# A change to a kernel

A Trainium2 kernel in raw Bass. Each change is traced through the code before it is run; then its result is given, and at the end why.

## The inputs

From the reference program:

~~~python
kernel_name = 'mk_adj_resnorm_d2_adj_r2_b2a982'
~~~

The reference program's inputs, by name, type and shape:

~~~text
x: float32 [64, 128, 384]
adj: bool [64, 128, 128]
L0_gnn_Wq: float32 [384, 384]
L0_gnn_bq: float32 [384]
L0_gnn_Wk: float32 [384, 384]
L0_gnn_bk: float32 [384]
L0_gnn_Wv: float32 [384, 384]
L0_gnn_bv: float32 [384]
L0_gnn_Wf: float32 [384, 384]
L0_gnn_bf: float32 [384]
L1_gnn_W: float32 [12, 384, 32]
L1_gnn_b: float32 [32]
L1_gnn_w_src: float32 [12, 32, 1]
L1_gnn_w_dst: float32 [12, 32, 1]
L1_gnn_H_w: float32 [384, 384]
L1_gnn_H_b: float32 [384]
~~~

## The kernel

This version passes the check below. Parts that the changes do not touch are left out, as marked.

~~~python
import math
from contextlib import ExitStack
import concourse.bass as bass
from concourse import mybir
F32 = mybir.dt.float32
F32R = mybir.dt.float32r
BF16 = mybir.dt.bfloat16
F16 = mybir.dt.float16
U8 = mybir.dt.uint8
ALU = mybir.AluOpType
ACT = mybir.ActivationFunctionType
AX = mybir.AxisListType
GRAPHS, N, D = 64, 128, 384
PAIRS = GRAPHS // 2
C = D // 128
H0 = 6
E0 = D // H0
H1 = 12
E1 = D // H1
# ... lines 20 to 25 stand in the diff
DONE_BY_DMA = 16
SMALL = 5
class Signal:
    def __init__(self, sem, stage, unit, back=0):
        self.sem, self.stage, self.unit, self.back = sem, stage, unit, back
class Turn:
# ... lines 32 to 37 left out
    def count(self, step, turns):
        turns -= self.behind
        if not self.loop:
            self.counts.add((turns, step.unit, step.back))
            return max(min(self.t + turns, PAIRS) * step.unit - step.back, 0)
        return self.registers[turns, step.unit, step.back]
    def now(self, step):
        return self.count(step, 1 - step.stage)
    def prev(self, step):
        return self.count(step, -step.stage)
# ... lines 48 to 52 left out
    def late(self, stage, function, *which):
        if self.runs(stage, 1):
            self.behind = 1
            function(*which)
            self.behind = 0
    def starts(self, stage):
        return not self.loop and self.pair(stage) == 0
# ... lines 60 to 92 left out
def two_layer_graph_attention(nc, x, x_t, adj, weights, biases, row_biases, out):
    with ExitStack() as ctx:
        def sb(name, shape, dt=F32):
            return ctx.enter_context(nc.sbuf_tensor(name, shape, dt))
        def signal(name, stage, unit=2):
            return Signal(ctx.enter_context(nc.semaphore(name)), stage, unit)
        def pair_of(name, stage):
            sem = ctx.enter_context(nc.semaphore(name))
            return [Signal(sem, stage, 2, 1 - g) for g in range(2)]
        w_hi = {n: sb(f"{n}_hi", [128, C, D], F32R) for n in WEIGHTS}
        w_lo = {n: sb(f"{n}_lo", [128, C, D], F32R) for n in WEIGHTS}
        column = {n: sb(f"{n}_col", [128, C]) for n in ("bq", "bk", "bv")}
        rows = {n: sb(f"{n}_rows", [128, size]) for n, size in
                (("b1", E1), ("w_sd", 2 * D))}
        ident = sb("ident", [128, 128])
        ident_bf = sb("ident_bf", [128, 128], BF16)
# ... lines 109 to 114 stand in the diff
        xt_hi = sb("xt_hi", [128, C, 2 * N], F32R)
        xt_lo = sb("xt_lo", [128, C, 2 * N], F32R)
        x_raw = sb("x_raw", [128, 2, D])
        adj0 = sb("adj0", [128, 2, N], U8)
# ... lines 119 to 121 left out
        q_hi = sb("q_hi", [128, C, 2 * N], F32R)
        q_lo = sb("q_lo", [128, C, 2 * N], F32R)
        k_hi = sb("k_hi", [128, C, 2 * N], F32R)
        k_lo = sb("k_lo", [128, C, 2 * N], F32R)
# ... lines 126 to 129 left out
        p0t_hi = sb("p0t_hi", [128, 2, H0 * N], F16)
        p0t_lo = sb("p0t_lo", [128, 2, H0 * N], F16)
        ctx_rcp = sb("ctx_rcp", [128, 2, H0])
        ctx_n = sb("ctx_n", [128, 2, D])
        ctx_hi = sb("ctx_hi", [128, 2, C, N], F32R)
        ctx_lo = sb("ctx_lo", [128, 2, C, N], F32R)
# ... lines 136 to 138 left out
        rstd = sb("rstd", [128, 2, 1])
        shift0 = sb("shift0", [128, 2, 1])
        x1 = sb("x1", [128, 2, D])
        x1_kept = sb("x1_kept", [128, 2, D])
# ... lines 143 to 149 stand in the diff
        sd_res = sb("sd_res", [128, 2, 2, H1])
        sd_parts = sb("sd_parts", [128, 2, 2, 64], BF16)
        sd_t = sb("sd_t", [128, 2, N], BF16)
        dst_row = sb("dst_row", [128, 2, H1, N], BF16)
        z = sb("z", [128, 2, H1 * N])
        z_max = sb("z_max", [128, 2, H1])
        p1_hi = sb("p1_hi", [128, 2, DMA_HEADS * N], F16)
        p1_lo = sb("p1_lo", [128, 2, DMA_HEADS * N], F16)
        p1t_hi = sb("p1t_hi", [128, 2, H1 * N], F16)
        p1t_lo = sb("p1t_lo", [128, 2, H1 * N], F16)
        f_rcp = sb("f_rcp", [128, 2, H1])
# ... lines 161 to 174 left out
        zp = ctx.enter_context(nc.psum_tensor("zp", [128, 3, 512], F32))
        fp = ctx.enter_context(nc.psum_tensor("fp", [128, 512], F32))
        w_loaded = {n: signal(f"{n}_loaded", 0, 1) for n in WEIGHTS}
        w_hi_ready = {n: signal(f"{n}_hi_ready", 0, 1) for n in WEIGHTS}
        w_lo_ready = {n: signal(f"{n}_lo_ready", 0, 1) for n in WEIGHTS}
        small_loaded = signal("small_loaded", 0, 1)
# ... lines 181 to 186 stand in the diff
        ones_ready = signal("ones_ready", 0, 1)
        heads_ready = signal("heads_ready", 0, 1)
        flat_ready = signal("flat_ready", 0, 1)
        consts_ready = signal("consts_ready", 0, 1)
        fills_ready = signal("fills_ready", 0, 1)
        passed = ctx.enter_context(nc.semaphore("passed"))
        xt_loaded = signal("xt_loaded", -1, DONE_BY_DMA)
        x_loaded = signal("x_loaded", -1, DONE_BY_DMA)
        adj0_loaded = signal("adj0_loaded", -1, DONE_BY_DMA)
        xt_split = signal("xt_split", -1)
        xt_hi_made = signal("xt_hi_made", -1)
        adj1_loaded = signal("adj1_loaded", 0, DONE_BY_DMA)
        mask0_ready = signal("mask0_ready", 0)
        qk_mm = [signal(f"qk_mm{j}", 0) for j in range(C)]
        qk_hi = [signal(f"qk_hi{j}", 0) for j in range(C)]
        qk_lo = [signal(f"qk_lo{j}", 0) for j in range(C)]
        sc_mm, sc_masked = pair_of("sc_mm", 0), pair_of("sc_masked", 0)
        sc_min, sc_exp = pair_of("sc_min", 0), pair_of("sc_exp", 0)
        v_mm, v_r = pair_of("v_mm", 0), pair_of("v_r", 0)
        v_done = [pair_of(f"v_done{i}", 0) for i in range(3)]
        pt_mm = [pair_of(f"pt_mm{k}", 0) for k in range(2)]
        pt_hi = [pair_of(f"pt_hi{k}", 0) for k in range(2)]
        pt_lo = [pair_of(f"pt_lo{k}", 0) for k in range(2)]
        ctx_mm, ctx_inv, ctx_ready = pair_of("ctx_mm", 0), pair_of("ctx_inv", 0), pair_of("ctx_ready", 0)
        ct_mm, ct_hi, ct_lo = pair_of("ct_mm", 0), pair_of("ct_hi", 0), pair_of("ct_lo", 0)
        pr_mm, y_ready, y_stats = pair_of("pr_mm", 0), pair_of("y_ready", 0), pair_of("y_stats", 0)
        y_mom, y_var, y_rstd = pair_of("y_mom", 0), pair_of("y_var", 0), pair_of("y_rstd", 0)
        x1_ready = pair_of("x1_ready", 0)
# ... lines 215 to 223 stand in the diff
        sdt_mm, sd_copied = signal("sdt_mm", 1), signal("sd_copied", 1)
        dst_flat = [signal(f"dst_flat{g}", 1, DONE_BY_DMA) for g in range(2)]
        z_mm, z_maxed = pair_of("z_mm", 1), pair_of("z_maxed", 1)
        z_copied, z_leaky = pair_of("z_copied", 1), pair_of("z_leaky", 1)
        z_sub, z_exp = pair_of("z_sub", 1), pair_of("z_exp", 1)
        w1_hi, w1_lo = pair_of("w1_hi", 1), pair_of("w1_lo", 1)
        wt_turned = [signal(f"wt_turned{g}", 1, 2 * DONE_BY_DMA) for g in range(2)]
        wt_mm, wt_hi, wt_lo = pair_of("wt_mm", 2), pair_of("wt_hi", 2), pair_of("wt_lo", 2)
        f_mm, f_inv, f_norm = pair_of("f_mm", 2), pair_of("f_inv", 2), pair_of("f_norm", 2)
        f_min, f_exp = pair_of("f_min", 2), pair_of("f_exp", 2)
        f_elu, f_diff, f_gated = pair_of("f_elu", 2), pair_of("f_diff", 2), pair_of("f_gated", 2)
        y2_ready, y2_stats, y2_mom = pair_of("y2_ready", 2), pair_of("y2_stats", 2), pair_of("y2_mom", 2)
        y2_var, y2_rstd, out_ready = pair_of("y2_var", 2), pair_of("y2_rstd", 2), pair_of("out_ready", 2)
        stored = [signal(f"stored{g}", 2, DONE_BY_DMA) for g in range(2)]
        norm0_shift, norm1_shift = pair_of("norm0_shift", 0), pair_of("norm1_shift", 2)
        readers = {"sdt": sd_copied}
        for j in range(C):
            readers[f"qk{j}"] = qk_lo[j]
        for g in range(2):
            readers.update({f"v{g}": v_r[g], f"h{g}": h_raw[g], f"g{g}": g_tanh[g], f"pr{g}": y_ready[g],
                            f"sc{g}": sc_masked[g], f"z{g}": z_leaky[g], f"ctx{g}": ctx_ready[g],
                            f"f{g}": f_norm[g], f"x1t{g}": x1t_l[g], f"ct{g}": ct_lo[g]})
            readers[f"wt{g}"] = wt_lo[g]
            readers.update({f"pt{g}{half}": pt_lo[half][g] for half in range(2)})
        def lin_bank(user):
            return lin[bank_of(user)]
        def tp_bank(user):
            return tp[bank_of(user)]
        staging = {"Wq": z[:, 0, 0:C * D], "Wk": z[:, 1, 0:C * D],
                   "Wv": p0[:, :, :].rearrange("p g n -> p (g n)")[:, 0:C * D],
                   "Wf": prod[:, :, :].rearrange("p g n -> p (g n)")[:, 0:C * D],
                   "W1": p1t_lo[:, :, :].rearrange("p g n -> p (g n)").bitcast(F32)[:, 0:C * D]}
        staging["Hw"] = staging["Wq"]
# ... lines 257 to 262 left out
        def _(sp):
            for i, n in enumerate(("bf", "Hb")):
                sp.dma_start(bias_row[:, i, :], row_biases[n].unsqueeze(0)).then_inc(bias_row_loaded.sem, 16)
            for n in ("Wq", "Wk", "Wv"):
                sp.dma_start(staging[n], weights[n]).then_inc(w_loaded[n].sem, 16)
            def other_loads():
                for n in ("bq", "bk", "bv"):
                    sp.dma_start(column[n][:, :], biases[n]).then_inc(small_loaded.sem, 16)
                for n in ("Wf", "W1"):
                    sp.dma_start(staging[n], weights[n]).then_inc(w_loaded[n].sem, 16)
                for n in rows:
                    sp.dma_start(rows[n][:, :], row_biases[n].partition_broadcast(128)).then_inc(small_loaded.sem, 16)
                sp.wait_ge(w_lo_ready["Wq"].sem, 1)
                sp.dma_start(staging["Hw"], weights["Hw"]).then_inc(w_loaded["Hw"].sem, 16)
                sp.wait_ge(bias_split.sem, 6)
                sp.dma_start(bias_rows[0:3, :, :], bias_parts[0:1, :, :, :]).then_inc(bias_loaded.sem, 16)
            def body(turn):
# ... lines 280 to 296 left out
                def targets_flat():
                    sp.wait_ge(sd_copied.sem, now(sd_copied))
                    turn.apart()
                    for g in range(2):
                        sp.wait_ge(z_mm[g].sem, prev(z_mm[g]))
                        turn.apart()
                        sp.dma_start(dst_row[3 * H1:3 * H1 + 3, g, :, :],
                                     sd_t[64:64 + 3 * H1, g, :]).then_inc(dst_flat[g].sem, 16)
# ... lines 305 to 343 left out
        def _(pe):
            def product(bank, left_hi, left_lo, right_hi, right_lo, opens=True):
                passes = [(left_hi, right_hi), (left_hi, right_lo), (left_lo, right_hi)]
                for k in range(C):
                    for i, (a, b) in enumerate(passes):
                        last = pe.matmul(bank, a(k), b(k), start=(opens and k == 0 and i == 0),
# ... lines 350 to 355 left out
            def body(turn):
# ... lines 357 to 361 left out
                def queries_keys(j):
# ... lines 363 to 368 left out
                    for i, n in enumerate(("Wq", "Wk")):
                        last = product(bank[:, 2 * N * i:2 * N * (i + 1)],
# ... lines 371 to 373 left out
                    last.then_inc(qk_mm[j].sem, 2)
                def x1_transposes(g):
# ... lines 376 to 378 left out
                    for k in range(C):
                        last = pe.transpose(bank[:, 128 * k:128 * (k + 1)], x1[:, g, 128 * k:128 * (k + 1)], ident[:, :])
                    last.then_inc(x1t_mm[g].sem, 1)
                def bias_product(bank, i):
                    pe.matmul(bank[:, 0:D], ones_bf[:, :], bias_rows[:, i, :], start=True, stop=False)
                def hidden(g):
                    bank_free(LIN_USERS, f"h{g}")
                    pe.wait_ge(x1t_l[g].sem, now(x1t_l[g]))
                    if turn.starts(1):
                        pe.wait_ge(w_lo_ready["W1"].sem, 1)
                    rows_product(lin_bank(f"h{g}"), lambda k: x1t_hi[:, g, k, :], lambda k: x1t_lo[:, g, k, :],
                                 "W1", True).then_inc(h_mm[g].sem, 1)
                def values(g):
# ... lines 392 to 395 left out
                    rows_product(lin_bank(f"v{g}"), lambda k: xt_hi[:, k, N * g:N * (g + 1)],
                                 lambda k: xt_lo[:, k, N * g:N * (g + 1)], "Wv", True).then_inc(v_mm[g].sem, 1)
                def gate_rows(g):
                    bank_free(LIN_USERS, f"g{g}")
                    pe.wait_ge(x1t_l[g].sem, now(x1t_l[g]))
                    if turn.starts(1):
                        pe.wait_ge(w_lo_ready["Hw"].sem, 1)
                    bias_product(lin_bank(f"g{g}"), 1)
                    rows_product(lin_bank(f"g{g}"), lambda k: x1t_hi[:, g, k, :], lambda k: x1t_lo[:, g, k, :],
                                 "Hw", False).then_inc(g_mm[g].sem, 1)
                def source_target_transposes():
                    pe.wait_ge(sd_3.sem, now(sd_3))
                    bank_free(TP_USERS, "sdt")
                    for g in range(2):
                        last = pe.transpose(tp_bank("sdt")[:, :].bitcast(BF16)[:, N * g:N * (g + 1)],
                                            sd_parts[:, g, :, :].rearrange("p a b -> p (a b)"), ident_bf[:, :])
                    last.then_inc(sdt_mm.sem, 2)
                def values_bias():
                    pe.wait_ge(w_lo_ready["Wf"].sem, 1)
# ... lines 415 to 423 stand in the diff
                    own = slice(N * g, N * (g + 1))
                    for j in range(C):
                        for i, (q, k) in enumerate(((q_hi, k_hi), (q_hi, k_lo), (q_lo, k_hi))):
                            for half in range(2):
                                p = slice(64 * half, 64 * half + 64)
                                last = pe.matmul(zp[:, half, N * j:N * (j + 1)], q[p, j, own], k[p, j, own],
                                                 start=(j == 0 and i == 0), stop=(i == 2), skip_group_check=True)
                    last.then_inc(sc_mm[g].sem, 1)
                def weights0_transposes(g, half):
# ... lines 433 to 435 left out
                    for i in range(3):
                        c = N * (3 * half + i)
                        last = pe.transpose(bank[:, N * i:N * (i + 1)], p0[:, g, c:c + N], ident[:, :])
                    last.then_inc(pt_mm[half][g].sem, 1)
# ... lines 440 to 445 stand in the diff
                        if h % 3 == 0:
                            pe.wait_ge(pt_lo[h // 3][g].sem, now(pt_lo[h // 3][g]))
                        head = 2 * (h % 3) + h // 3
                        o = fp[:, (E0 + 1) * head:(E0 + 1) * (head + 1)]
                        hi, lo = p0t_hi[:, g, N * h:N * (h + 1)], p0t_lo[:, g, N * h:N * (h + 1)]
                        for i in range(3):
                            pe.matmul(o, hi, v_part[i][:, g, head, :], start=(h == 0 and i == 0), stop=False,
                                      skip_group_check=True)
                        for i in range(2):
                            last = pe.matmul(o, lo, v_part[i][:, g, head, :], start=False, stop=(i == 1),
                                             skip_group_check=True)
                    last.then_inc(ctx_mm[g].sem, 1)
                def context_transposes(g):
# ... lines 459 to 461 left out
                    for k in range(C):
                        last = pe.transpose(bank[:, 128 * k:128 * (k + 1)], ctx_n[:, g, 128 * k:128 * (k + 1)], ident[:, :])
                    last.then_inc(ct_mm[g].sem, 1)
                def project(g):
# ... lines 466 to 469 left out
                    bias_product(lin_bank(f"pr{g}"), 0)
                    rows_product(lin_bank(f"pr{g}"), lambda k: ctx_hi[:, g, k, :], lambda k: ctx_lo[:, g, k, :],
                                 "Wf", False).then_inc(pr_mm[g].sem, 1)
                def attention1(g):
# ... lines 474 to 478 left out
                    m = mask1[:, g:g + 1, :].to_broadcast([128, 4, N])
# ... lines 480 to 483 left out
                    for b in range(3):
                        last = pe.matmul(zp[:, b, :], sd_t[:, g, :], flat_rows[:, 512 * b:512 * (b + 1)],
                                         start=False, stop=True)
                    last.then_inc(z_mm[g].sem, 1)
                def weights1_transposes(g):
# ... lines 489 to 491 left out
                    for i in range(PE_HEADS):
                        last = pe.transpose(bank[:, N * i:N * (i + 1)], z[:, g, N * i:N * (i + 1)], ident[:, :])
                    last.then_inc(wt_mm[g].sem, 1)
# ... lines 495 to 513 stand in the diff
                turn.late(2, attend1, 0, 2)
                turn.late(1, hidden, 1)
                turn.late(0, weights0_transposes, 0, 1)
                turn.late(0, weights0_transposes, 0, 0)
# ... lines 518 to 548 left out
        def _(act):
            def weight_high(n):
                act.wait_ge(w_loaded[n].sem, 16)
# ... lines 552 to 556 left out
            def other_weights():
                act.wait_ge(small_loaded.sem, 16 * SMALL)
                act.activation(column["bq"][:, :], column["bq"][:, :], ACT.Copy, scale=-SCALE0).then_inc(bq_ready.sem, 1)
                act.wait_ge(bq_ready.sem, 1)
                act.activation(x1t_hi[:, 0, :, :], column["bv"][:, :].unsqueeze(2).to_broadcast([128, C, N]),
                               ACT.Copy).then_inc(bv_ready.sem, 1)
                for n in ("Wf", "W1", "Hw"):
                    weight_high(n)
                act.wait_ge(heads_ready.sem, 4)
                for g in range(2):
                    act.activation(dst_row[0:36, g, :, :], row_head[:, :].unsqueeze(2).to_broadcast([36, H1, N]),
                                   ACT.Copy).then_inc(flat_ready.sem, 1)
            def body(turn):
                now, prev = turn.now, turn.prev
                def queries_keys(j):
                    act.wait_ge(qk_mm[j].sem, now(qk_mm[j]))
                    act.wait_ge(sc_mm[1].sem, prev(sc_mm[1]))
                    bank = lin_bank(f"qk{j}")
# ... lines 575 to 577 left out
                def x1_high(g):
                    act.wait_ge(x1t_mm[g].sem, now(x1t_mm[g]))
                    act.wait_ge(g_mm[g].sem, prev(g_mm[g]))
                    act.wait_ge(h_mm[g].sem, prev(h_mm[g]))
                    act.activation(x1t_hi[:, g, :, :].rearrange("p c n -> p (c n)"), tp_bank(f"x1t{g}")[:, 0:D],
                                   ACT.Copy).then_inc(x1t_h[g].sem, 1)
                def hidden_tanh(g):
                    act.wait_ge(h_mm[g].sem, now(h_mm[g]))
                    act.wait_ge(sd_prod[g].sem, prev(sd_prod[g]))
                    act.activation(th[:, g, :], lin_bank(f"h{g}")[:, 0:D], ACT.Tanh).then_inc(h_tanh[g].sem, 1)
                def hidden_part1(g):
                    act.wait_ge(h_raw[g].sem, now(h_raw[g]))
# ... lines 590 to 599 stand in the diff
                    act.activation(v_part[0][:, g, :, 0:E0],
                                   lin_bank(f"v{g}")[:, 0:D].rearrange("p (a e) -> p a e", a=H0),
                                   ACT.Copy).then_inc(v_done[0][g].sem, 1)
                def value_part2(g):
                    act.wait_ge(v_r[g].sem, now(v_r[g]))
                    act.activation(v_part[1][:, g, :, 0:E0], v_res[:, g, :].rearrange("p (a e) -> p a e", a=H0),
                                   ACT.Copy).then_inc(v_done[1][g].sem, 1)
                def source_target_copy():
# ... lines 608 to 611 left out
                    act.activation(sd_t[:, :, :].rearrange("p g n -> p (g n)"),
                                   tp_bank("sdt")[:, :].bitcast(BF16)[:, 0:2 * N], ACT.Copy)\
                        .then_inc(sd_copied.sem, 2)
                def gate_tanh(g):
                    act.wait_ge(g_mm[g].sem, now(g_mm[g]))
                    act.wait_ge(f_gated[g].sem, now(f_gated[g]))
                    act.activation(gate[:, g, :], lin_bank(f"g{g}")[:, 0:D], ACT.Tanh, scale=0.5)\
                        .then_inc(g_tanh[g].sem, 1)
                def gate_quarter(g):
                    act.wait_ge(g_tanh[g].sem, now(g_tanh[g]))
                    act.activation(gate[:, g, :], gate[:, g, :], ACT.Copy, bias=0.25, scale=0.25)\
                        .then_inc(g_plus[g].sem, 1)
                def scores_exp(g):
                    act.wait_ge(sc_min[g].sem, now(sc_min[g]))
                    for h in range(H0):
                        last = act.activation(p0[:, g, N * h:N * (h + 1)], p0[:, g, N * h:N * (h + 1)], ACT.Exp,
                                              bias=p0_min[:, g, h:h + 1], scale=-1.0)
                    last.then_inc(sc_exp[g].sem, 1)
                def z_copy(g):
# ... lines 631 to 633 left out
                    act.activation(z[:, g, :], zp[:, :, :].rearrange("p b n -> p (b n)"), ACT.Copy)\
                        .then_inc(z_copied[g].sem, 1)
                def weights0_high(g, half):
                    act.wait_ge(pt_mm[half][g].sem, now(pt_mm[half][g]))
                    act.wait_ge(ctx_mm[g].sem, prev(ctx_mm[g]))
                    act.activation(p0t_hi[:, g, 3 * N * half:3 * N * (half + 1)], tp_bank(f"pt{g}{half}")[:, 0:3 * N],
                                   ACT.Copy, scale=PSCALE).then_inc(pt_hi[half][g].sem, 1)
                def context_high(g):
                    act.wait_ge(ct_mm[g].sem, now(ct_mm[g]))
                    act.wait_ge(pr_mm[g].sem, prev(pr_mm[g]))
                    act.activation(ctx_hi[:, g, :, :].rearrange("p c n -> p (c n)"), tp_bank(f"ct{g}")[:, 0:D],
                                   ACT.Copy).then_inc(ct_hi[g].sem, 1)
# ... lines 646 to 654 left out
                def weights1_high(g):
                    act.wait_ge(z_exp[g].sem, now(z_exp[g]))
                    act.wait_ge(wt_turned[g].sem, prev(wt_turned[g]))
                    act.activation(p1_hi[:, g, :], z[:, g, PE_HEADS * N:], ACT.Copy).then_inc(w1_hi[g].sem, 1)
                def turned1_high(g):
                    act.wait_ge(wt_mm[g].sem, now(wt_mm[g]))
                    act.wait_ge(f_mm[g].sem, prev(f_mm[g]))
                    act.activation(p1t_hi[:, g, 0:PE_HEADS * N], tp_bank(f"wt{g}")[:, :], ACT.Copy)\
# ... lines 663 to 671 left out
                def next_x_high():
                    act.wait_ge(xt_loaded.sem, now(xt_loaded))
                    for j in range(C):
# ... lines 675 to 677 left out
                    act.activation(xt_hi[:, :, :].rearrange("p c n -> p (c n)"),
                                   xt_raw[:, :, :].rearrange("p c n -> p (c n)"), ACT.Copy).then_inc(xt_hi_made.sem, 2)
# ... lines 680 to 684 left out
                turn.step(0, queries_keys, 0)
                turn.late(1, gate_tanh, 0)
                turn.late(0, context_high, 0)
                turn.late(1, z_copy, 0)
# ... lines 689 to 698 stand in the diff
                turn.late(0, norm0, 0)
                turn.late(1, weights1_high, 0)
                turn.step(0, queries_keys, 2)
                turn.step(1, x1_high, 0)
# ... lines 703 to 720 left out
                turn.late(1, gate_quarter, 1)
                turn.step(2, elu_exp, 0)
            turns(act, passed, body, other_weights)
        @block.vector
# ... lines 725 to 730 stand in the diff
            dve.memset(sd_parts[:, :, 1, 3 * H1:], 0.0)
            dve.memset(ones_bf[:, :], 1.0)
            dve.memset(bias_rows[:, :, :], 0.0)
            dve.memset(dst_row[:, :, :, :], 0.0)
            dve.memset(log_scale[:, :], math.log(PSCALE))
            dve.memset(half_neg[:, :], -0.5).then_inc(fills_ready.sem, 1)
            def weight_low(n):
                dve.wait_ge(w_hi_ready[n].sem, 1)
                hi, lo = (w[n][:, :, :].rearrange("p c d -> p (c d)") for w in (w_hi, w_lo))
                if n == "Wq":
                    low = dve.scalar_tensor_tensor(out=lo, in0=staging[n], scalar=-SCALE0, in1=hi.bitcast(F32),
                                                   op0=ALU.mult, op1=ALU.subtract)
                else:
                    low = dve.tensor_tensor(lo, staging[n], hi.bitcast(F32), ALU.subtract)
                low.then_inc(w_lo_ready[n].sem, 1)
            for n in ("Wq", "Wk", "Wv"):
                weight_low(n)
            dve.wait_ge(fills_ready.sem, 1)
            def other_weights():
                dve.wait_ge(small_loaded.sem, 16 * SMALL)
                dve.wait_ge(bias_row_loaded.sem, 32)
                dve.wait_ge(bq_ready.sem, 1)
# ... lines 753 to 759 stand in the diff
                def queries_keys(j):
                    dve.wait_ge(qk_hi[j].sem, now(qk_hi[j]))
                    dve.wait_ge(sc_mm[1].sem, prev(sc_mm[1]))
                    bank = lin_bank(f"qk{j}")
                    dve.scalar_tensor_tensor(out=q_lo[:, j, :], in0=bank[:, 0:2 * N],
                                             scalar=column["bq"][:, j:j + 1], in1=q_hi[:, j, :].bitcast(F32),
                                             op0=ALU.add, op1=ALU.subtract)
                    dve.scalar_tensor_tensor(out=k_lo[:, j, :], in0=bank[:, 2 * N:4 * N],
                                             scalar=column["bk"][:, j:j + 1], in1=k_hi[:, j, :].bitcast(F32),
                                             op0=ALU.add, op1=ALU.subtract).then_inc(qk_lo[j].sem, 2)
                def x1_low(g):
                    dve.wait_ge(x1t_h[g].sem, now(x1t_h[g]))
                    dve.wait_ge(g_mm[g].sem, prev(g_mm[g]))
                    dve.wait_ge(h_mm[g].sem, prev(h_mm[g]))
                    dve.tensor_tensor(x1t_lo[:, g, :, :].rearrange("p c n -> p (c n)"), tp_bank(f"x1t{g}")[:, 0:D],
                                      x1t_hi[:, g, :, :].rearrange("p c n -> p (c n)").bitcast(F32), ALU.subtract)\
                        .then_inc(x1t_l[g].sem, 1)
                def value_residue(g):
                    dve.wait_ge(v_done[0][g].sem, now(v_done[0][g]))
                    dve.wait_ge(v_done[2][g].sem, prev(v_done[2][g]))
                    dve.tensor_tensor(v_res[:, g, :].rearrange("p (a e) -> p a e", a=H0),
                                      lin_bank(f"v{g}")[:, 0:D].rearrange("p (a e) -> p a e", a=H0),
# ... lines 782 to 792 stand in the diff
                                      AX.X, ALU.add).then_inc(sd_sum[g].sem, 1)
                def source_target_part1():
                    dve.wait_ge(sd_sum[0].sem, now(sd_sum[0]))
                    dve.wait_ge(sd_sum[1].sem, now(sd_sum[1]))
                    dve.wait_ge(sdt_mm.sem, prev(sdt_mm))
                    dve.tensor_copy(sd_parts[:, :, :, 0:H1], sd[:, :, :, :]).then_inc(sd_1.sem, 2)
                def source_target_residue():
                    dve.wait_ge(sd_1.sem, now(sd_1))
                    dve.tensor_tensor(sd_res[:, :, :, :], sd[:, :, :, :], sd_parts[:, :, :, 0:H1], ALU.subtract)\
                        .then_inc(sd_r.sem, 2)
                def source_target_part2():
                    dve.wait_ge(sd_r.sem, now(sd_r))
                    dve.tensor_copy(sd_parts[:, :, :, H1:2 * H1], sd_res[:, :, :, :]).then_inc(sd_2.sem, 2)
                def source_target_part3():
                    dve.wait_ge(sd_2.sem, now(sd_2))
                    dve.tensor_tensor(sd_parts[:, :, :, 2 * H1:3 * H1], sd_res[:, :, :, :],
                                      sd_parts[:, :, :, H1:2 * H1], ALU.subtract).then_inc(sd_3.sem, 2)
                def bias_row_parts():
                    dve.wait_ge(bv_mm.sem, 1)
                    dve.tensor_tensor(bias_row[:, 0, :], bias_row[:, 0, :], fp[0:1, 0:D], ALU.add).then_inc(bias_split.sem, 1)
# ... lines 813 to 815 left out
                    dve.tensor_tensor(bias_res[:, :, :], bias_row[:, :, :], bias_parts[:, 0, :, :], ALU.subtract)\
                        .then_inc(bias_split.sem, 1)
                    dve.wait_ge(bias_split.sem, 3)
                    dve.tensor_copy(bias_parts[:, 1, :, :], bias_res[:, :, :]).then_inc(bias_split.sem, 1)
                    dve.wait_ge(bias_split.sem, 4)
                    dve.tensor_tensor(bias_res[:, :, :], bias_res[:, :, :], bias_parts[:, 1, :, :], ALU.subtract)\
# ... lines 822 to 830 stand in the diff
                        dve.wait_ge(pt_mm[half][g].sem, prev(pt_mm[half][g]))
                    dve.tensor_tensor(p0[:, g, :].rearrange("p (b a n) -> p b a n", b=2, a=C),
                                      zp[:, 0:2, 0:C * N].rearrange("p b (a n) -> p b a n", a=C),
                                      mask0[:, g:g + 1, :].unsqueeze(1).to_broadcast([128, 2, C, N]), ALU.add)\
                        .then_inc(sc_masked[g].sem, 1)
                def scores_min(g):
                    dve.wait_ge(sc_masked[g].sem, now(sc_masked[g]))
                    dve.wait_ge(sc_exp[g].sem, prev(sc_exp[g]))
                    dve.tensor_reduce(p0_min[:, g, :], p0[:, g, :].rearrange("p (h n) -> p h n", h=H0), AX.X, ALU.min)\
                        .then_inc(sc_min[g].sem, 1)
                def weights0_low(g, half):
# ... lines 842 to 845 left out
                    dve.scalar_tensor_tensor(out=p0t_lo[:, g, c], in0=bank[:, 0:3 * N], scalar=PSCALE,
                                             in1=p0t_hi[:, g, c], op0=ALU.mult, op1=ALU.subtract)\
                        .then_inc(pt_lo[half][g].sem, 1)
                def context_inverse(g):
                    dve.wait_ge(ctx_mm[g].sem, now(ctx_mm[g]))
                    s = fp[:, 0:H0 * (E0 + 1)].rearrange("p (a e) -> p a e", a=H0)
                    dve.reciprocal(ctx_rcp[:, g, :].unsqueeze(2), s[:, :, E0:]).then_inc(ctx_inv[g].sem, 1)
                def context_norm(g):
                    dve.wait_ge(ctx_inv[g].sem, now(ctx_inv[g]))
                    s = fp[:, 0:H0 * (E0 + 1)].rearrange("p (a e) -> p a e", a=H0)
                    dve.tensor_tensor(ctx_n[:, g, :].rearrange("p (a e) -> p a e", a=H0), s[:, :, 0:E0],
                                      ctx_rcp[:, g, :].unsqueeze(2).to_broadcast([128, H0, E0]), ALU.mult)\
                        .then_inc(ctx_ready[g].sem, 1)
                def context_low(g):
                    dve.wait_ge(ct_hi[g].sem, now(ct_hi[g]))
                    dve.wait_ge(pr_mm[g].sem, prev(pr_mm[g]))
                    dve.tensor_tensor(ctx_lo[:, g, :, :].rearrange("p c n -> p (c n)"), tp_bank(f"ct{g}")[:, 0:D],
                                      ctx_hi[:, g, :, :].rearrange("p c n -> p (c n)").bitcast(F32), ALU.subtract)\
                        .then_inc(ct_lo[g].sem, 1)
                def add_residual(g):
# ... lines 866 to 868 left out
                    dve.tensor_tensor(y[:, g, :], lin_bank(f"pr{g}")[:, 0:D], x_raw[:, g, :], ALU.add).then_inc(y_ready[g].sem, 1)
# ... lines 870 to 876 left out
                def variance0(g):
                    dve.wait_ge(y_mom[g].sem, now(y_mom[g]))
                    dve.tensor_scalar(rstd[:, g, :], moments[:, g, 1:2], EPS, None, ALU.add).then_inc(y_var[g].sem, 1)
                def shift_norm0(g):
                    dve.wait_ge(y_rstd[g].sem, now(y_rstd[g]))
                    dve.wait_ge(x1_ready[g].sem, prev(x1_ready[g]))
                    dve.tensor_scalar(shift0[:, g, :], moments[:, g, 0:1], rstd[:, g, :], -1.0, ALU.mult, ALU.mult)\
                        .then_inc(norm0_shift[g].sem, 1)
                def z_leak(g):
                    dve.wait_ge(z_copied[g].sem, now(z_copied[g]))
                    dve.scalar_tensor_tensor(out=z[:, g, :], in0=zp[:, :, :].rearrange("p b n -> p (b n)"), scalar=0.2,
                                             in1=z[:, g, :], op0=ALU.mult, op1=ALU.max).then_inc(z_leaky[g].sem, 1)
                def z_maxima(g):
                    dve.wait_ge(z_leaky[g].sem, now(z_leaky[g]))
                    dve.wait_ge(z_sub[g].sem, prev(z_sub[g]))
                    dve.tensor_reduce(z_max[:, g, :], z[:, g, :].rearrange("p (a n) -> p a n", a=H1),
                                      AX.X, ALU.max).then_inc(z_maxed[g].sem, 1)
                def turned1_low(g):
                    dve.wait_ge(wt_hi[g].sem, now(wt_hi[g]))
                    dve.wait_ge(f_mm[g].sem, prev(f_mm[g]))
                    dve.tensor_tensor(p1t_lo[:, g, 0:PE_HEADS * N], tp_bank(f"wt{g}")[:, :],
                                      p1t_hi[:, g, 0:PE_HEADS * N], ALU.subtract).then_inc(wt_lo[g].sem, 1)
                def features_inverse(g):
                    dve.wait_ge(f_mm[g].sem, now(f_mm[g]))
                    s = fp[:, 0:H1 * (E1 + 1)].rearrange("p (a e) -> p a e", a=H1)
                    dve.reciprocal(f_rcp[:, g, :].unsqueeze(2), s[:, :, E1:]).then_inc(f_inv[g].sem, 1)
                def features_norm(g):
# ... lines 904 to 912 stand in the diff
                    dve.tensor_scalar(f_neg[:, g, :], f[:, g, :], 0.0, None, ALU.min).then_inc(f_min[g].sem, 1)
                def elu(g):
                    dve.wait_ge(f_exp[g].sem, now(f_exp[g]))
                    dve.scalar_tensor_tensor(out=f[:, g, :], in0=f_neg[:, g, :], scalar=-1.0, in1=f[:, g, :],
                                             op0=ALU.add, op1=ALU.max).then_inc(f_elu[g].sem, 1)
# ... lines 918 to 924 left out
                def variance1(g):
                    dve.wait_ge(y2_mom[g].sem, now(y2_mom[g]))
                    dve.tensor_scalar(rstd2[:, g, :], moments2[:, g, 1:2], EPS / 4, None, ALU.add)\
                        .then_inc(y2_var[g].sem, 1)
                def shift_norm1(g):
                    dve.wait_ge(y2_rstd[g].sem, now(y2_rstd[g]))
                    dve.wait_ge(out_ready[g].sem, prev(out_ready[g]))
                    dve.tensor_scalar(shift1[:, g, :], moments2[:, g, 0:1], rstd2[:, g, :], -1.0, ALU.mult, ALU.mult)\
# ... lines 933 to 996 left out
        def _(pool):
# ... lines 998 to 1004 left out
            for part in range(3):
                pool.wait_ge(heads_ready.sem, 1 + part)
                pool.affine_select(out=row_head[:, :], in_=row_head[:, :], compare_op=ALU.not_equal, fill=1.0,
                                   base=-H1 * part, pattern=[[-1, H1]], channel_multiplier=1)\
# ... lines 1009 to 1013 left out
            def body(turn):
                now, prev = turn.now, turn.prev
                def mask0_bias():
# ... lines 1017 to 1019 left out
                    pool.tensor_scalar(mask0[:, :, :], adj0[:, :, :], -1.0, -MASKED, ALU.add, ALU.mult)\
                        .then_inc(mask0_ready.sem, 2)
                def mask1_bias():
# ... lines 1023 to 1025 left out
                    pool.tensor_scalar(mask1[:, :, :], adj1[:, :, :], -1.0, MASKED, ALU.add, ALU.mult)\
                        .then_inc(mask1_ready.sem, 2)
                def source_target_products(g):
                    pool.wait_ge(h_tanh[g].sem, now(h_tanh[g]))
                    pool.wait_ge(sd_sum[g].sem, prev(sd_sum[g]))
                    pool.tensor_tensor(prod[:, g, :].rearrange("p (s d) -> p s d", s=2),
# ... lines 1032 to 1047 stand in the diff
                                       v_part[1][:, g, :, 0:E0], ALU.subtract).then_inc(v_done[2][g].sem, 1)
                def next_x_low():
                    pool.wait_ge(xt_hi_made.sem, now(xt_hi_made))
                    pool.tensor_tensor(xt_lo[:, :, :].rearrange("p c n -> p (c n)"),
                                       xt_raw[:, :, :].rearrange("p c n -> p (c n)"),
                                       xt_hi[:, :, :].rearrange("p c n -> p (c n)").bitcast(F32), ALU.subtract)\
# ... lines 1054 to 1060 left out
                def z_subtract(g):
                    pool.wait_ge(z_maxed[g].sem, now(z_maxed[g]))
                    zs = z[:, g, :].rearrange("p (a n) -> p a n", a=H1)
                    pool.tensor_tensor(zs, zs, z_max[:, g, :].unsqueeze(2).to_broadcast([128, H1, N]), ALU.subtract)\
                        .then_inc(z_sub[g].sem, 1)
                def weights1_low(g):
                    pool.wait_ge(w1_hi[g].sem, now(w1_hi[g]))
                    pool.wait_ge(wt_turned[g].sem, prev(wt_turned[g]))
                    pool.tensor_tensor(p1_lo[:, g, :], z[:, g, PE_HEADS * N:], p1_hi[:, g, :], ALU.subtract).then_inc(w1_lo[g].sem, 1)
                def features_difference(g):
                    pool.wait_ge(f_elu[g].sem, now(f_elu[g]))
                    pool.wait_ge(x1_copied[g].sem, prev(x1_copied[g]))
                    pool.tensor_tensor(f[:, g, :], f[:, g, :], x1_kept[:, g, :], ALU.subtract).then_inc(f_diff[g].sem, 1)
                def gated_features(g):
                    pool.wait_ge(f_diff[g].sem, now(f_diff[g]))
                    pool.wait_ge(g_plus[g].sem, prev(g_plus[g]))
                    pool.tensor_tensor(f[:, g, :], f[:, g, :], gate[:, g, :], ALU.mult).then_inc(f_gated[g].sem, 1)
                def mix(g):
                    pool.wait_ge(f_gated[g].sem, now(f_gated[g]))
                    pool.wait_ge(x1_copied[g].sem, prev(x1_copied[g]))
                    pool.wait_ge(out_ready[g].sem, prev(out_ready[g]))
                    pool.tensor_tensor(y2[:, g, :], f[:, g, :], x1_kept[:, g, :], ALU.add).then_inc(y2_ready[g].sem, 1)
                turn.late(2, features_difference, 1)
# ... lines 1084 to 1096 stand in the diff
                turn.late(2, deviation1, 1)
                turn.late(0, deviation0, 1)
                turn.step(0, value_part3, 0)
                turn.late(1, weights1_low, 1)
# ... lines 1101 to 1108 left out
def kernel(x, adj, L0_gnn_Wq, L0_gnn_bq, L0_gnn_Wk, L0_gnn_bk, L0_gnn_Wv, L0_gnn_bv, L0_gnn_Wf, L0_gnn_bf,
# ... lines 1110 to 1119 left out
    def chunked(a):
        return np.asarray(a).reshape(C, 128, D).transpose(1, 0, 2).reshape(128, C * D)
    x, adj = np.asarray(x), np.asarray(adj)
    x_d = given("x", x)
    x_t = given("x_t", x.reshape(PAIRS, 2 * N, C, 128).transpose(0, 3, 2, 1))
    adj_d = given("adj", adj)
    weights = {
# ... lines 1127 to 1129 left out
        "Wf": given("Wf", chunked(L0_gnn_Wf)),
        "W1": given("W1", chunked(np.asarray(L1_gnn_W).transpose(1, 0, 2).reshape(D, D))),
        "Hw": given("Hw", chunked(np.asarray(L1_gnn_H_w).T)),
# ... lines 1133 to 1145 left out
~~~

## The check

Each version is built for the chip and then run in the instruction-level simulator with its race detector on. The run must end, and the outputs must be finite and agree with the reference within bounds. A version can fail by a data race, a semaphore race, a deadlock, NaN or inf, wrong values, a read of memory that it has not written, or a refusal by the build. The simulator fills memory that was never written with NaN and refuses most reads of bytes that still belong to an earlier tile.

## Change 1, to the kernel above

~~~diff
--- before.py
+++ after.py
@@ -20,6 +20,9 @@
 EPS = 1e-5
 SCALE0 = float(E0) ** -0.5
 MASKED = 9e15
+HALF_TOP = 16384.0
+X1_TOP = 20.0
+assert X1_TOP ** 2 > D
 PSCALE = 16384.0
 PE_HEADS, DMA_HEADS = 4, 8
 WEIGHTS = ("Wq", "Wk", "Wv", "Wf", "W1", "Hw")
@@ -109,6 +112,10 @@
         row_head = sb("row_head", [36, H1], BF16)
         half_neg = sb("half_neg", [128, 1])
         log_scale = sb("log_scale", [128, 1])
+        w1_max = sb("w1_max", [128, 1], BF16)
+        b1_max = sb("b1_max", [128, 1])
+        h_unit = sb("h_unit", [128, 1])
+        h_scale = sb("h_scale", [128, 1])
         bias_rows = sb("bias_rows", [128, 2, D], BF16)
         ones_bf = sb("ones_bf", [128, 128], BF16)
         xt_raw = sb("xt_raw", [128, C, 2 * N])
@@ -143,7 +150,7 @@
         x1t_hi = sb("x1t_hi", [128, 2, C, N], F32R)
         x1t_lo = sb("x1t_lo", [128, 2, C, N], F32R)
         th = sb("th", [128, 2, D])
-        h_part = [sb(f"h_part{i}", [128, 2, H1, E1 + 1], BF16) for i in range(3)]
+        h_part = [sb(f"h_part{i}", [128, 2, H1, E1 + 1], F16) for i in range(2)]
         h_res = sb("h_res", [128, 2, D])
         prod = sb("prod", [128, 2, 2 * D])
         sd = sb("sd", [128, 2, 2, H1])
@@ -181,6 +188,9 @@
         bv_ready = signal("bv_ready", 0, 1)
         bq_ready = signal("bq_ready", 0, 1)
         bv_mm = signal("bv_mm", 0, 1)
+        tops_found = signal("tops_found", 0, 1)
+        top_mm = signal("top_mm", 0, 1)
+        unit_made = signal("unit_made", 0, 1)
         bias_row_loaded = signal("bias_row_loaded", 0, 1)
         bias_split = signal("bias_split", 0, 1)
         bias_loaded = signal("bias_loaded", 0, 1)
@@ -215,9 +225,9 @@
         mask1_ready = signal("mask1_ready", 1)
         x1_copied = [signal(f"x1_copied{g}", 1, DONE_BY_DMA) for g in range(2)]
         x1t_mm, x1t_h, x1t_l = pair_of("x1t_mm", 1), pair_of("x1t_h", 1), pair_of("x1t_l", 1)
-        h_mm, h_tanh, h_r = pair_of("h_mm", 1), pair_of("h_tanh", 1), pair_of("h_r", 1)
+        h_mm, h_tanh = pair_of("h_mm", 1), pair_of("h_tanh", 1)
         h_raw = pair_of("h_raw", 1)
-        h_done = [pair_of(f"h_done{i}", 1) for i in range(3)]
+        h_done = [pair_of(f"h_done{i}", 1) for i in range(2)]
         g_mm, g_tanh, g_plus = pair_of("g_mm", 1), pair_of("g_tanh", 1), pair_of("g_plus", 1)
         sd_prod, sd_sum = pair_of("sd_prod", 1), pair_of("sd_sum", 1)
         sd_1, sd_r, sd_2, sd_3 = (signal(f"sd_{i}", 1) for i in ("part1", "res", "part2", "part3"))
@@ -415,9 +425,14 @@
                     pe.wait_ge(bv_ready.sem, 2)
                     rows_product(fp, lambda k: x1t_hi[:, 0, k, :], lambda k: x1t_lo[:, 0, k, :],
                                  "Wf", True).then_inc(bv_mm.sem, 1)
+                def hidden_top():
+                    pe.wait_ge(tops_found.sem, 2)
+                    pe.wait_ge(bv_mm.sem, 1)
+                    pe.matmul(fp[:, D:D + 1], ones_bf[:, :], w1_max[:, :], start=True, stop=True).then_inc(top_mm.sem, 1)
                 def scores(g):
                     if turn.starts(0) and g == 0:
                         values_bias()
+                        hidden_top()
                     bank_free(ZP_USERS, f"sc{g}")
                     for j in range(C):
                         pe.wait_ge(qk_lo[j].sem, now(qk_lo[j]))
@@ -440,6 +455,7 @@
                 def attend0(g):
                     if turn.starts(0) and g == 0:
                         pe.wait_ge(bias_split.sem, 1)
+                        pe.wait_ge(unit_made.sem, 1)
                     bank_free(FP_USERS, f"ctx{g}")
                     pe.wait_ge(v_done[2][g].sem, now(v_done[2][g]))
                     for h in range(H0):
@@ -495,19 +511,17 @@
                 def attend1(g, k):
                     if k == 0:
                         bank_free(FP_USERS, f"f{g}")
-                        pe.wait_ge(h_done[2][g].sem, prev(h_done[2][g]))
+                        pe.wait_ge(h_done[1][g].sem, prev(h_done[1][g]))
                         pe.wait_ge(wt_lo[g].sem, now(wt_lo[g]))
                     if k == 1:
                         pe.wait_ge(wt_turned[g].sem, prev(wt_turned[g]))
                     for h in range(4 * k, 4 * k + 4):
                         o = fp[:, (E1 + 1) * h:(E1 + 1) * (h + 1)]
                         hi, lo = p1t_hi[:, g, N * h:N * (h + 1)], p1t_lo[:, g, N * h:N * (h + 1)]
-                        for i in range(3):
+                        for i in range(2):
                             pe.matmul(o, hi, h_part[i][:, g, h, :], start=(h == 0 and i == 0), stop=False,
                                       skip_group_check=True)
-                        for i in range(2):
-                            last = pe.matmul(o, lo, h_part[i][:, g, h, :], start=False, stop=(i == 1),
-                                             skip_group_check=True)
+                        last = pe.matmul(o, lo, h_part[0][:, g, h, :], start=False, stop=True, skip_group_check=True)
                     if k == 2:
                         last.then_inc(f_mm[g].sem, 1)
                 turn.late(2, attend1, 0, 1)
@@ -590,10 +604,6 @@
                     act.wait_ge(f_mm[g].sem, now(f_mm[g]))
                     act.activation(h_part[0][:, g, :, 0:E1], h_res[:, g, :].rearrange("p (a e) -> p a e", a=H1),
                                    ACT.Copy).then_inc(h_done[0][g].sem, 1)
-                def hidden_part2(g):
-                    act.wait_ge(h_r[g].sem, now(h_r[g]))
-                    act.activation(h_part[1][:, g, :, 0:E1], h_res[:, g, :].rearrange("p (a e) -> p a e", a=H1),
-                                   ACT.Copy).then_inc(h_done[1][g].sem, 1)
                 def value_part1(g):
                     act.wait_ge(v_mm[g].sem, now(v_mm[g]))
                     act.wait_ge(ctx_mm[g].sem, prev(ctx_mm[g]))
@@ -689,10 +699,8 @@
                 turn.step(0, value_part1, 0)
                 turn.late(0, context_high, 1)
                 turn.late(1, hidden_part1, 1)
-                turn.late(1, hidden_part2, 0)
                 turn.late(1, z_copy, 1)
                 turn.late(1, gate_tanh, 1)
-                turn.late(1, hidden_part2, 1)
                 turn.step(0, value_part2, 0)
                 turn.late(1, z_exponent, 0)
                 turn.step(0, queries_keys, 1)
@@ -725,6 +733,7 @@
         def _(dve):
             for i in range(3):
                 dve.memset(v_part[i][:, :, :, E0:], 1.0 if i == 0 else 0.0)
+            for i in range(2):
                 dve.memset(h_part[i][:, :, :, E1:], 1.0 if i == 0 else 0.0)
             dve.memset(sd_parts[:, :, 0, 3 * H1:3 * H1 + 3], 1.0)
             dve.memset(sd_parts[:, :, 0, 3 * H1 + 3:], 0.0)
@@ -753,7 +762,13 @@
                 dve.wait_ge(bv_ready.sem, 1)
                 dve.tensor_tensor(x1t_lo[:, 0, :, :], column["bv"][:, :].unsqueeze(2).to_broadcast([128, C, N]),
                                   x1t_hi[:, 0, :, :].bitcast(F32), ALU.subtract).then_inc(bv_ready.sem, 1)
-                for n in ("Wf", "W1", "Hw"):
+                dve.tensor_reduce(b1_max[:, :], rows["b1"][:, :], AX.X, ALU.max, apply_absolute_value=True)\
+                    .then_inc(tops_found.sem, 1)
+                weight_low("Wf")
+                dve.wait_ge(w_loaded["W1"].sem, 16)
+                dve.tensor_reduce(w1_max[:, :], staging["W1"], AX.X, ALU.max, apply_absolute_value=True)\
+                    .then_inc(tops_found.sem, 1)
+                for n in ("W1", "Hw"):
                     weight_low(n)
             def body(turn):
                 now, prev = turn.now, turn.prev
@@ -782,11 +797,14 @@
                                       v_part[0][:, g, :, 0:E0], ALU.subtract).then_inc(v_r[g].sem, 1)
                 def hidden_raised(g):
                     dve.wait_ge(h_tanh[g].sem, now(h_tanh[g]))
-                    dve.wait_ge(h_done[2][g].sem, prev(h_done[2][g]))
-                    dve.tensor_tensor(h_res[:, g, :].rearrange("p (a e) -> p a e", a=H1),
-                                      lin_bank(f"h{g}")[:, 0:D].rearrange("p (a e) -> p a e", a=H1),
-                                      rows["b1"][:, :].unsqueeze(1).to_broadcast([128, H1, E1]), ALU.add)\
-                        .then_inc(h_raw[g].sem, 1)
+                    dve.wait_ge(h_done[1][g].sem, prev(h_done[1][g]))
+                    if turn.starts(1):
+                        dve.wait_ge(unit_made.sem, 4)
+                    dve.scalar_tensor_tensor(out=h_res[:, g, :].rearrange("p (a e) -> p a e", a=H1),
+                                             in0=lin_bank(f"h{g}")[:, 0:D].rearrange("p (a e) -> p a e", a=H1),
+                                             scalar=h_scale[:, :],
+                                             in1=rows["b1"][:, :].unsqueeze(1).to_broadcast([128, H1, E1]),
+                                             op0=ALU.mult, op1=ALU.add).then_inc(h_raw[g].sem, 1)
                 def source_target_sums(g):
                     dve.wait_ge(sd_prod[g].sem, now(sd_prod[g]))
                     dve.tensor_reduce(sd[:, g, :, :], prod[:, g, :].rearrange("p (s a e) -> p s a e", s=2, a=H1),
@@ -822,9 +840,23 @@
                         .then_inc(bias_split.sem, 1)
                     dve.wait_ge(bias_split.sem, 5)
                     dve.tensor_copy(bias_parts[:, 2, :, :], bias_res[:, :, :]).then_inc(bias_split.sem, 1)
+                def hidden_unit():
+                    dve.wait_ge(top_mm.sem, 1)
+                    dve.wait_ge(tops_found.sem, 2)
+                    dve.scalar_tensor_tensor(out=h_unit[:, :], in0=fp[:, D:D + 1], scalar=1.02 * X1_TOP * C,
+                                             in1=b1_max[:, :], op0=ALU.mult, op1=ALU.add).then_inc(unit_made.sem, 1)
+                    dve.wait_ge(unit_made.sem, 1)
+                    dve.tensor_scalar(h_unit[:, :], h_unit[:, :], 1 / HALF_TOP, 1e-30, ALU.mult, ALU.max)\
+                        .then_inc(unit_made.sem, 1)
+                    dve.wait_ge(unit_made.sem, 2)
+                    dve.reciprocal(h_scale[:, :], h_unit[:, :]).then_inc(unit_made.sem, 1)
+                    dve.wait_ge(unit_made.sem, 3)
+                    dve.tensor_scalar(rows["b1"][:, :], rows["b1"][:, :], h_scale[:, :], None, ALU.mult)\
+                        .then_inc(unit_made.sem, 1)
                 def scores_masked(g):
                     if turn.starts(0) and g == 0:
                         bias_row_parts()
+                        hidden_unit()
                     dve.wait_ge(mask0_ready.sem, now(mask0_ready))
                     dve.wait_ge(sc_mm[g].sem, now(sc_mm[g]))
                     for half in range(2):
@@ -904,9 +936,10 @@
                     dve.wait_ge(f_inv[g].sem, now(f_inv[g]))
                     s = fp[:, 0:H1 * (E1 + 1)].rearrange("p (a e) -> p a e", a=H1)
                     dve.wait_ge(y2_ready[g].sem, prev(y2_ready[g]))
-                    dve.tensor_tensor(f[:, g, :].rearrange("p (a e) -> p a e", a=H1), s[:, :, 0:E1],
-                                      f_rcp[:, g, :].unsqueeze(2).to_broadcast([128, H1, E1]), ALU.mult)\
-                        .then_inc(f_norm[g].sem, 1)
+                    dve.scalar_tensor_tensor(out=f[:, g, :].rearrange("p (a e) -> p a e", a=H1), in0=s[:, :, 0:E1],
+                                             scalar=h_unit[:, :],
+                                             in1=f_rcp[:, g, :].unsqueeze(2).to_broadcast([128, H1, E1]),
+                                             op0=ALU.mult, op1=ALU.mult).then_inc(f_norm[g].sem, 1)
                 def features_negative(g):
                     dve.wait_ge(f_norm[g].sem, now(f_norm[g]))
                     dve.wait_ge(f_elu[g].sem, prev(f_elu[g]))
@@ -1032,16 +1065,11 @@
                                        th[:, g:g + 1, :].to_broadcast([128, 2, D]),
                                        rows["w_sd"][:, :].rearrange("p (s d) -> p s d", s=2), ALU.mult)\
                         .then_inc(sd_prod[g].sem, 1)
-                def hidden_residue(g):
+                def hidden_low(g):
                     pool.wait_ge(h_done[0][g].sem, now(h_done[0][g]))
-                    pool.wait_ge(h_raw[g].sem, now(h_raw[g]))
-                    hs = h_res[:, g, :].rearrange("p (a e) -> p a e", a=H1)
-                    pool.tensor_tensor(hs, hs, h_part[0][:, g, :, 0:E1], ALU.subtract).then_inc(h_r[g].sem, 1)
-                def hidden_part3(g):
-                    pool.wait_ge(h_done[1][g].sem, now(h_done[1][g]))
                     pool.wait_ge(f_mm[g].sem, now(f_mm[g]))
-                    pool.tensor_tensor(h_part[2][:, g, :, 0:E1], h_res[:, g, :].rearrange("p (a e) -> p a e", a=H1),
-                                       h_part[1][:, g, :, 0:E1], ALU.subtract).then_inc(h_done[2][g].sem, 1)
+                    pool.tensor_tensor(h_part[1][:, g, :, 0:E1], h_res[:, g, :].rearrange("p (a e) -> p a e", a=H1),
+                                       h_part[0][:, g, :, 0:E1], ALU.subtract).then_inc(h_done[1][g].sem, 1)
                 def value_part3(g):
                     pool.wait_ge(v_done[1][g].sem, now(v_done[1][g]))
                     pool.tensor_tensor(v_part[2][:, g, :, 0:E0], v_res[:, g, :].rearrange("p (a e) -> p a e", a=H0),
@@ -1084,13 +1112,11 @@
                 turn.late(2, mix, 0)
                 turn.late(2, gated_features, 1)
                 turn.late(2, mix, 1)
-                turn.late(1, hidden_residue, 0)
                 turn.step(0, mask0_bias)
-                turn.late(1, hidden_residue, 1)
-                turn.late(1, hidden_part3, 0)
+                turn.late(1, hidden_low, 0)
                 turn.late(1, z_subtract, 0)
                 turn.late(0, deviation0, 0)
-                turn.late(1, hidden_part3, 1)
+                turn.late(1, hidden_low, 1)
                 turn.late(2, deviation1, 0)
                 turn.late(1, z_subtract, 1)
                 turn.late(1, weights1_low, 0)
~~~

### Trace

1. The diff, in order.
 - Constants HALF_TOP, X1_TOP and an assert.
 - New [128,1] buffers: w1_max (BF16), b1_max, h_unit, h_scale.
 - h_part goes from three BF16 buffers to two F16.
 - New semaphores tops_found, top_mm, unit_made. h_r and h_done[2] go.
 - PE: hidden_top writes `fp[:, D:D+1]`; attend0 gains a unit_made wait; attend1 runs three matmuls per head instead of five.
 - ACT: hidden_part2 goes.
 - DVE: memsets split, two absolute-max reductions, hidden_raised and features_norm scaled, hidden_unit added.
 - Pool: hidden_residue and hidden_part3 become hidden_low, and the call list follows.

2. Constants and space. D = 384 and 20² = 400 > 384, so the assert holds. The new columns are tiny. Each h_part buffer has 2·12·33 elements of 2 bytes, 1584 bytes per partition, and one of three goes, so space shrinks. Three semaphores come and two go.

3. Is h_part initialised and of legal type? The tail column is set by `for i in range(2): dve.memset(h_part[i][:, :, :, E1:], 1.0 if i == 0 else 0.0)`. Columns 0:E1 come from hidden_part1 (part 0) and hidden_low (part 1). p1t_hi and p1t_lo are F16, so both matmul operands are now F16. The first matmul at h = 0, i = 0 opens the bank; the last is `o, lo, h_part[0]`, so the denominator still gets hi and lo times 1.0.

4. Does removing a part lose a wait? hidden_part2 waited on h_r, and hidden_residue on h_done[0] and h_raw. hidden_low waits h_done[0], whose producer already waited h_raw, and f_mm, which protects the old h_part[1]. Its completion is h_done[1]. attend1 waits `h_done[1][g]` and hidden_raised waits `prev(h_done[1][g])` before rewriting h_res. For pair 0, h_raw, h_done[0], h_done[1], f_mm follow one chain. Pool runs hidden_low(0) before z_subtract(0), where hidden_part3(0) stood, so no wait is turned round.

5. Can the F16 values overflow? w1_max is a per-partition maximum over 3·384 weights. The ones matmul sums 128 of these, and the factor 1.02·20·3 covers the C chunks, bf16 rounding and normalised x1. Adding b1_max and dividing by 16384 makes |h|·h_scale at most about 16384, below the F16 maximum. A scaled value far below that still has a residue above F16's finest step for the needed accuracy. features_norm multiplies by h_unit, undoing it. Values are sound.

6. Are the reductions ordered? b1_max follows `small_loaded` in other_weights; w1_max follows `dve.wait_ge(w_loaded["W1"].sem, 16)`. Each increments tops_found by 1; PE and hidden_unit wait for 2, so both are complete. The reduction is a maximum into bf16, not a sum. Whether the builder objects to that narrow output, the Trainium skill does not say.

7. The unit_made chain. DVE increments to 1 (bound), waits 1, then 2 (divide in place), waits 2, then 3 (reciprocal), waits 3, then 4 (b1 scaled). All increments come from one engine, each gated by the one before. hidden_raised waits 4 when turn.starts(1), before h_scale and the new b1 are read. features_norm is later on the same engine, so h_unit is visible.

8. Deadlock? hidden_top waits tops_found = 2. That needs the W1 load, weight_low("Wf") and the two reductions, and values_bias already needs w_lo_ready["Wf"]. No cycle shows. The placement of other_weights inside turns is in left-out lines.

9. The fp bank. fp is [128, 512] F32, 2 KiB per partition, one bank. values_bias writes columns 0:384 and posts bv_mm = 1. The reader is `dve.wait_ge(bv_mm.sem, 1)` then `bias_row[:, 0, :], fp[0:1, 0:D]`, whose completion is bias_split = 1. hidden_top is `pe.wait_ge(tops_found.sem, 2)`, `pe.wait_ge(bv_mm.sem, 1)`, then a matmul into `fp[:, D:D+1]`, all four quadrants of that bank.

10. Does anything order that matmul against the DVE read? The wait on tops_found concerns reductions that come before bias_row_parts on DVE, so it does not cover the read. The wait on bv_mm is PE's own signal, and the same one releases DVE. The bias_split wait stands only in attend0, later on PE. In the other direction, DVE waits top_mm only in hidden_unit, after bias_row_parts has read fp. So the PE write and DVE read are unordered.

11. Are disjoint columns a defence? Columns 384 and 0:383 share no bytes, but the Trainium skill's PSUM page states that two engines on one bank and quadrant at once collide even at disjoint columns, and that guarding must be by bank and quadrant. DVE reads partition 0, in quadrant 0; the matmul writes quadrant 0 too. The kernel's other code keeps to that rule: hidden_raised waits h_tanh although it reads only the bank ACT read and th is not its input. The overlap depends on when DVE reaches bias_row_parts; if DVE comes there late, the matmul ends first. No line enforces that.

12. After the bank. hidden_unit's read of column D is ordered by top_mm, and attend0 waits unit_made ≥ 1 before overwriting fp, so that read closes. start=True on column D clears written-bits, but the earlier group has ended and its data stay. scalar_tensor_tensor in features_norm has one PSUM input, in0, and is legal.

13. Weighing. Arithmetic, handover of h parts and progress hold on the printed lines. One fault remains: hidden_top's write to fp against the read in bias_row_parts, with only bv_mm before both. It is a matter of ordering, and a detector working from semaphores, or one seeing overlap, should report it as a bank conflict. The forecast is a data race; the doubt is whether overlap really occurs on the simulated schedule.

Verdict before the run: it fails with a data race (chance of passing: 37 in 100).

### Result

The version failed with a data race.

~~~text
PsumBankConflict: PSUM bank conflict (core 0): PE WRITE(fp) and the earlier DVE READ(fp) both use PSUM bank 7, partitions 0-31, and nothing orders them: the earlier instruction is DVE instruction #30 and engine PE is only synchronized with DVE instructions through #27.
Prior Instruction I-3858 : DVE TensorTensor wait:S[bv_mm]>=1 out=[dt.float32@y2_set:[[768, 1], [1, 384]]] in=[dt.float32@y2_set:[[768, 1], [1, 384]], dt.float32@fp_set:[[512, 1], [1, 384]]] op=AluOpType.add  update:S[bias_split]++1
Current Instruction I-435 :  PE Matmult wait:S[bv_mm]>=1 out=[dt.float32@fp_set+384:[[512, 128], [1, 1]]] in=[dt.bfloat16@w1_max_set:[[1, 128], [1, 1]], dt.bfloat16@ones_bf_set:[[128, 128], [1, 128]]] start_tensor_calc=True stop_tensor_calc=True tile_size=(128, 128) tile_position=(0, 0)  update:S[top_mm]++1
~~~

## Trying a fix

Steps 9 to 11 found it: PE's top matmul at `fp_set+384` and DVE instruction #30, the `bias_split` add, share bank 7, and PE knows DVE only through #27. Issuing `hidden_top` before `values_bias` lets `bv_mm` cover both writes without a new wait on DVE.

~~~diff
--- before.py
+++ after.py
@@ -428,10 +428,9 @@
                 def hidden_top():
                     pe.wait_ge(tops_found.sem, 2)
-                    pe.wait_ge(bv_mm.sem, 1)
                     pe.matmul(fp[:, D:D + 1], ones_bf[:, :], w1_max[:, :], start=True, stop=True).then_inc(top_mm.sem, 1)
                 def scores(g):
                     if turn.starts(0) and g == 0:
+                        hidden_top()
                         values_bias()
-                        hidden_top()
                     bank_free(ZP_USERS, f"sc{g}")
                     for j in range(C):
~~~

Both PE writes to `fp` now precede `bv_mm`, on which DVE's first read waits, and `attend0` still waits for both reads. The reductions that raise `tops_found` come before `bias_row_parts`, with its wait for `bv_mm`, on DVE, so no cycle is added. The opening matmul of `values_bias` clears written-bits over column D but leaves its data, as later transposes do to earlier slices. Residual doubt concerns the simulator's view of that and a hidden fault in the scaling; passing is likely. Chance of passing: 84 in 100.

The patched version passed the check.

The run confirms the new order. In the simulator it also agrees with column D keeping its data after `values_bias` clears its written-bits, but it is no close test of that value, since `h_scale` and `h_unit` cancel in the output. The patched version was not run on a chip. The patch cures the fault and keeps the whole change. `values_bias` now stands behind the wait for `tops_found`.

## Why change 1 failed

The rule comes from the Trainium skill's page on PSUM: accesses of two engines are to be kept apart by bank and quadrant, whatever the columns. Before the change, `values_bias` was the one printed PE write to `fp` ahead of `attend0`, and `attend0` waits for `bias_split`. That wait closed the DVE read before PE wrote the bank again.

By that page, an actual overlap on a chip raises `PSUM_COLLISION` and can corrupt the read; whether the two overlap there is not run.

The trace in hindsight. The forecast was right. Step 10 decided it, after step 9 set out the accesses, and step 11 rightly refused disjoint columns as a defence.

The result settles the doubt in step 13: the message objects because "nothing orders them", and says nothing of an overlap in time. The place of `other_weights` in step 8 rests on left-out lines, and so does the normalised x1 behind the bound in step 5. The patched version keeps those parts, and its pass agrees with the conclusions on values and progress.

To carry over. When a change adds a matmul into spare columns of a PSUM bank that another engine reads or writes in the same quadrants, check for a wait that orders the two accesses, in either direction. A signal that releases both sides orders neither against the other.
